# A change to a kernel

A Trainium2 kernel in raw Bass. Each change is traced through the code before it is run; then its result is given, and at the end why.

## The inputs

From the reference program:

~~~python
kernel_name = 'mk_early_fusion_d1_tok_img2048_r4_0b6e7c'
~~~

The reference program's inputs, by name, type and shape:

~~~text
x: float32 [8, 256, 64, 2]
txt: float32 [8, 128, 512]
L0_tok_log_dt: float32 [256]
L0_tok_B_ri: float32 [256, 64, 2]
L0_tok_inv_A_real: float32 [256, 64]
L0_tok_A_imag: float32 [256, 64]
L0_attn_Wq: float32 [512, 512]
L0_attn_Wk: float32 [128, 512]
L0_attn_Wv: float32 [128, 512]
L0_attn_Wo: float32 [512, 512]
L0_ffn_gate_w: float32 [64, 512]
L0_ffn_w_gate: float32 [64, 512, 352]
L0_ffn_w_up: float32 [64, 512, 352]
L0_ffn_w_down: float32 [64, 352, 512]
L0_ffn_sw_gate: float32 [512, 704]
L0_ffn_sw_up: float32 [512, 704]
L0_ffn_sw_down: float32 [704, 512]
~~~

## The kernel

This version passes the check below. Parts that the changes do not touch are left out, as marked.

~~~python
from contextlib import ExitStack
import numpy as np
import concourse.bass as bass
from concourse import mybir
F32 = mybir.dt.float32
F32R = mybir.dt.float32r
BF16 = mybir.dt.bfloat16
U32 = mybir.dt.uint32
ALU = mybir.AluOpType
ACT = mybir.ActivationFunctionType
AX = mybir.AxisListType
P = 128
def state_space_phase(nc, x, log_dt, B_ri, inv_A_real, A_imag, ident_in, h_dram, bulk,
                      Wq, Wk, Wv, Wo, gate_w, WxT, WoT, gwT):
    CH, H, N, _ = x.shape
    NA, STEP = h_dram.shape[1], h_dram.shape[3]
    HALF = H // 2
    CHUNK = 16
    NCHUNK = HALF // CHUNK
    QCH = 2 * CHUNK
    CA = CH * NA
    with ExitStack() as ctx:
        def sb(name, shape, dt=F32):
            return ctx.enter_context(nc.sbuf_tensor(name, shape, dt))
        def ps(name, shape, dt=F32):
            return ctx.enter_context(nc.psum_tensor(name, shape, dt))
        def sem(name):
            return ctx.enter_context(nc.semaphore(name))
        C = sb("ss_C", [P, CH, 2, N, 2])
        Bn = sb("ss_B", [P, 2, N, 2])
        ar = sb("ss_ar", [P, 2, N])
        ai = sb("ss_ai", [P, 2, N])
        dt = sb("ss_dt", [P, 2])
        ident = sb("ss_ident", [P, P])
        xr = sb("ss_xr", [P, 2, N])
        xi = sb("ss_xi", [P, 2, N])
        dr = sb("ss_dr", [P, 2, N])
        inv = sb("ss_inv", [P, 2, N])
        t1 = sb("ss_t1", [P, 2, N])
        t2 = sb("ss_t2", [P, 2, N])
        t3 = sb("ss_t3", [P, 2, N])
        zg = sb("ss_zg", [P, 4, 2, N])
# ... lines 43 to 55 stand in the diff
        D = Wq.shape[1]
        KC = D // P
        NE = gate_w.shape[0]
        weights = [(wm, o) for wm in (Wq, Wk, Wv, Wo) for o in range(wm.shape[0] // P)]
        NW = len(weights)
        NX = NW - Wo.shape[0] // P
        rows = bulk[:, 0:NW * D].rearrange("p (n d) -> p n d", n=NW)
        grow = bulk[0:NE, NW * D:(NW + 1) * D]
        passing = [C[:].rearrange("p c s n r -> p (c s n r)")[:, j * KC * P:(j + 1) * KC * P]
                   .rearrange("p (k o) -> p k o", k=KC) for j in range(2)]
        def halves(n):
            if n < NX:
                return [WxT[:, r, :, n * P:(n + 1) * P] for r in range(2)]
            return [WoT[:, r, :, (n - NX) * P:(n - NX + 1) * P] for r in range(2)]
        psT = ps("ss_psT", [P, 5, 4, P])
        psK = ps("ss_psK", [P, 2, 512])
        loaded = sem("ss_loaded")
        exps = sem("ss_exps")
        zg_ready = sem("ss_zg_ready")
        turned = sem("ss_turned")
# ... lines 76 to 81 stand in the diff
        dve_step = sem("ss_dve_step")
        w_loaded = sem("ss_w_loaded")
        w_turned = sem("ss_w_turned")
        w_passed = sem("ss_w_passed")
        w_hi_done = sem("ss_w_hi_done")
        w_lo_done = sem("ss_w_lo_done")
        block = ctx.enter_context(nc.Block())
        HPB = 512 // STEP
        NBANK = CHUNK // HPB
        @block.sync
        def _(sp):
            sp.dma_start(ar[:], inv_A_real.rearrange("(s p) n -> p s n", p=P)).then_inc(loaded, 16)
            sp.dma_start(ai[:], A_imag.rearrange("(s p) n -> p s n", p=P)).then_inc(loaded, 16)
            with nc.allow_non_contiguous_dma(reason="256 values of log_dt"):
                sp.dma_start(dt[:], log_dt.rearrange("(s p) -> p s", p=P)).then_inc(loaded, 16)
            sp.dma_start(Bn[:].rearrange("p s n r -> p s (n r)"),
                         B_ri.rearrange("(s p) n r -> p s (n r)", p=P)).then_inc(loaded, 16)
            sp.dma_start(ident[:], ident_in).then_inc(loaded, 16)
            for s in range(2):
                sp.dma_start(C[:, :, s].rearrange("p c n r -> p c (n r)"),
                             x[:, s * P:(s + 1) * P].rearrange("c p n r -> p c (n r)")).then_inc(loaded, 16)
            for n, (wm, o) in enumerate(weights):
                sp.dma_start(rows[:, n], wm[o * P:(o + 1) * P, :]).then_inc(w_loaded, 16)
            sp.dma_start(grow, gate_w).then_inc(w_loaded, 16)
            for k in range(NCHUNK):
                sp.wait_ge(evacuated, NBANK * (k + 1))
                for s in range(2):
                    h0 = s * HALF + k * CHUNK
                    sp.dma_start(h_dram[:, :, h0:h0 + CHUNK, :].rearrange("c a h b -> (c a) (h b)"),
                                 out[s * CA:(s + 1) * CA, k % 2].rearrange("p h b -> p (h b)"))\
                        .then_inc(stored[k % 2], 16)
            for j in range(2):
                sp.wait_ge(stored[j], 16 * 2 * NCHUNK // 2)
        @block.scalar
        def _(act):
            act.wait_ge(loaded, 16 * 7)
            nc.scalar.activation(ar[:], ar[:], ACT.Exp).then_inc(exps, 1)
            nc.scalar.activation(dt[:], dt[:], ACT.Exp).then_inc(exps, 1)
            act.wait_ge(e_read, 1)
            for n in range(NW):
                if n >= 2:
                    act.wait_ge(w_lo_done, n - 1)
                act.wait_ge(w_turned, n + 1)
                turned_block = psK[:, n % 2, :].rearrange("p (k o) -> p k o", k=KC)
                nc.scalar.activation(passing[n % 2], turned_block, ACT.Copy).then_inc(w_passed, 1)
                nc.scalar.activation(halves(n)[0], turned_block, ACT.Copy).then_inc(w_hi_done, 1)
# ... lines 128 to 133 stand in the diff
                for j in range(NBANK):
                    n = k * NBANK + j
# ... lines 136 to 141 stand in the diff
            def link(ins):
                chain[0] += 1
# ... lines 144 to 154 stand in the diff
                link(V.tensor_scalar(xi[:, s], ai[:, s], dt[:, s:s + 1], 0.5, ALU.mult, ALU.mult))
            V.tensor_scalar(dr[:], xr[:], -1.0, 1.0, ALU.mult, ALU.add)
            V.tensor_tensor(t1[:], xr[:], xr[:], ALU.mult)
            link(V.tensor_tensor(t2[:], xi[:], xi[:], ALU.mult))
            link(V.tensor_tensor(inv[:], dr[:], dr[:], ALU.mult))
            link(V.tensor_tensor(inv[:], inv[:], t2[:], ALU.add))
            link(V.reciprocal(inv[:], inv[:]))
            link(V.tensor_tensor(t1[:], t1[:], t2[:], ALU.add))
            link(V.tensor_scalar(t1[:], t1[:], -1.0, 1.0, ALU.mult, ALU.add))
            V.tensor_tensor(zg[:, 0], t1[:], inv[:], ALU.mult)
            link(V.scalar_tensor_tensor(out=zg[:, 1], in0=xi[:], scalar=2.0, in1=inv[:], op0=ALU.mult, op1=ALU.mult))
            for s in range(2):
                link(V.tensor_scalar(inv[:, s], inv[:, s], dt[:, s:s + 1], 2.0, ALU.mult, ALU.mult))
            V.tensor_tensor(t1[:], Bn[:, :, :, 0], dr[:], ALU.mult)
            V.tensor_tensor(t2[:], Bn[:, :, :, 1], xi[:], ALU.mult)
            V.tensor_tensor(t3[:], Bn[:, :, :, 0], xi[:], ALU.mult)
            link(V.tensor_tensor(xr[:], Bn[:, :, :, 1], dr[:], ALU.mult))
            V.tensor_tensor(t1[:], t1[:], t2[:], ALU.subtract)
            link(V.tensor_tensor(t3[:], t3[:], xr[:], ALU.add))
            V.tensor_tensor(zg[:, 2], t1[:], inv[:], ALU.mult)
            V.tensor_tensor(zg[:, 3], t3[:], inv[:], ALU.mult).then_inc(zg_ready, 1)
            dve.wait_ge(turned, 1)
            link(V.tensor_copy(zgT[:], psT[:, 0]))
            dve.wait_ge(turned, 2)
            Cr = psT[:, 1:3].rearrange("p u v h -> p (u v) h")
            Ci = psT[:, 3:5].rearrange("p u v h -> p (u v) h")
            g = [zgT[:, 2 + r:3 + r, :].to_broadcast([P, CH, HALF]) for r in range(2)]
            V.tensor_tensor(e[:, 0], Cr, g[0], ALU.mult)
            V.tensor_tensor(e[:, 1], Ci, g[1], ALU.mult)
            V.tensor_tensor(e[:, 2], Cr, g[1], ALU.mult)
            link(V.tensor_tensor(e[:, 3], Ci, g[0], ALU.mult))
            V.tensor_tensor(E[:, 0], e[:, 0], e[:, 1], ALU.subtract)
            link(V.scalar_tensor_tensor(out=E[:, 1], in0=e[:, 2], scalar=-1.0, in1=e[:, 3],
                                        op0=ALU.mult, op1=ALU.subtract))
            def squared(re, im, a, b):
                V.tensor_tensor(wt[:, 0], a, b, ALU.add)
# ... lines 191 to 214 stand in the diff
                V.tensor_tensor(o[1], u[0], v[1], ALU.mult)
                link(V.tensor_tensor(t[1], u[1], v[0], ALU.mult))
# ... lines 217 to 253 stand in the diff
                if k % 2 == 0:
# ... lines 255 to 265 stand in the diff
            G = nc.gpsimd
            for n in range(NW):
                pool.wait_ge(w_passed, n + 1)
                pool.wait_ge(w_hi_done, n + 1)
                hi, lo = halves(n)
                G.tensor_tensor(lo, passing[n % 2], hi, ALU.subtract).then_inc(w_lo_done, 1)
        @block.tensor
        def _(pe):
            T = nc.tensor
            pe.wait_ge(loaded, 16 * 7)
            for r in range(2):
                for c in range(CH):
                    m = T.transpose(psT[:, 1 + 2 * r + c // 4, c % 4, :], C[:, c, :, :, r].rearrange("p s n -> p (s n)"),
                                    ident[:])
            m.then_inc(e_read, 1)
            pe.wait_ge(zg_ready, 1)
            for j in range(4):
                m = T.transpose(psT[:, 0, j, :], zg[:, j].rearrange("p s n -> p (s n)"), ident[:])
            m.then_inc(turned, 2)
            pe.wait_ge(w_loaded, 16 * (NW + 1))
            for n in range(NW + 1):
                if n >= 2:
                    pe.wait_ge(w_hi_done, n - 1)
                for k in range(KC):
                    ks = slice(k * P, (k + 1) * P)
                    if n < NW:
                        m = T.transpose(psK[:, n % 2, ks], rows[:, n, ks], ident[:])
                    else:
                        m = T.transpose(psK[:, n % 2, k * NE:(k + 1) * NE], grow[:, ks], ident[0:NE, 0:NE])
                m.then_inc(w_turned, 1)
            pe.wait_ge(w_hi_done, NW + 1)
            for k in range(NCHUNK):
                pe.wait_ge(q_ready, k // 2 + 1)
                pe.wait_ge(p_ready, k + 1)
                for j in range(NBANK):
                    n = k * NBANK + j
                    if n >= 2:
# ... lines 303 to 314 stand in the diff
ROUTE_STEPS = 11
def shape_constants(B, SEQ, E, CAP):
    HD = 32
    NT = SEQ // P
    inv = (np.float32(1.0) / np.float32(10000.0) ** (np.arange(0, HD, 2, dtype=np.float32) / np.float32(HD))).astype(np.float32)
    f = np.arange(SEQ, dtype=np.float32)[:, None] * inv[None]
    emb = np.concatenate([f, f], axis=-1)
    sign = np.where(np.arange(HD) < HD // 2, -1.0, 1.0).astype(np.float32)
    tiles = lambda a: np.ascontiguousarray(a.reshape(NT, P, HD).transpose(1, 0, 2))
    t = np.arange(P)
    return {
        "cos": tiles(np.cos(emb).astype(np.float32)),
        "sin": tiles(np.sin(emb).astype(np.float32) * sign),
        "ident": np.eye(P, dtype=np.float32),
        "upper": np.stack([(t[:, None] < t[None]).astype(np.float32), np.ones((P, P), np.float32)], axis=1),
        "tok": (t[:, None] + P * np.arange(NT)[None]).astype(np.float32),
        "slot": np.stack([np.broadcast_to(np.arange(E, dtype=np.float32), (P, E)),
                          np.broadcast_to(CAP * np.arange(E, dtype=np.float32), (P, E))]),
        "empty": (B * SEQ + np.arange(E * CAP) % CAP).astype(np.uint32)[:, None],
    }
def wait(engine, semaphore, value):
    if type(value) is int and value <= 0:
        return
    engine.wait_ge(semaphore, value)
def wait_apart(engine, semaphore, value, carrier):
    if type(value) is int and value <= 0:
        return
    engine.wait_ge(semaphore, value)
    engine.sem_inc(carrier, 1)
def attention_phase(nc, h_dram, txt, tabs, WxT, WoT, gwT, acc, xrow, x2T_dram, slot_table, consts, bulk,
                    load_ahead):
    (cos_in, sin_in, ident_in, upper_in, tok_in, slot_in) = tabs
    B, NA, S0, STEP = h_dram.shape
    D = NA * STEP
    SEQ = S0 + txt.shape[1]
    NT = SEQ // P
    KC = D // P
    NH, NKV, HD = 16, 4, 32
    HT = NH + NKV
    REP = NH // NKV
    E, TOPK, CAP = 64, 6, 64
    SPLIT = 3 * HD
    QR = SPLIT + 1
    NSLOT = E * CAP
    RING = 2 * REP
    EPS = 1e-5
    with ExitStack() as ctx:
        def sb(name, shape, dt=F32):
            return ctx.enter_context(nc.sbuf_tensor(name, shape, dt))
        def sem(name):
            return ctx.enter_context(nc.semaphore(name))
        ident = sb("at_ident", [P, P])
        identb = sb("at_identb", [P, P], BF16)
        ones = sb("at_ones", [P, HD])
        upper = sb("at_upper", [P, 2, P], BF16)
        cos = sb("at_cos", [P, NT, HD])
        sin = sb("at_sin", [P, NT, HD])
        mhalf = sb("at_mhalf", [P, NT])
        xn = sb("at_xn", [P, NT, D])
        hr = sb("at_hr", [P, NT, D])
        bn = sb("at_bn", [P, NT, 6])
        mv = sb("at_mv", [P, NT, 2])
        ve = sb("at_ve", [P, NT])
        rstd = sb("at_rstd", [P, NT])
        shift = sb("at_shift", [P, NT])
        bn2 = sb("at_bn2", [P, NT, 6])
        mv2 = sb("at_mv2", [P, NT, 2])
        ve2 = sb("at_ve2", [P, NT])
        rstd2 = sb("at_rstd2", [P, NT])
        shift2 = sb("at_shift2", [P, NT])
        xT = sb("at_xT", [P, 2, KC, SEQ], F32R)
        oTs = sb("at_oTs", [P, 2, KC, SEQ], F32R)
        r1 = sb("at_r1", [P, 2, HT, HD])
        r2 = sb("at_r2", [P, 2, HT, HD])
        Q3 = sb("at_Q3", [P, NT, HT, QR])
        qb = sb("at_qb", [P, NT, 5, P], BF16)
        qbT = sb("at_qbT", [P, NT, 5, P], BF16)
        vn = sb("at_vn", [P, NT, NKV * HD])
        vv = sb("at_v", [P, NT, NKV * HD])
        QT = sb("at_QT", [QR, HT, SEQ], F32R)
# ... lines 395 to 421 left out
        names = """consts_in consts_ok ones_ok a_in r_in var_ready rstd_ready xn_ready x_turned xhi_ready
            xlo_ready q_ready kv_ready rope_q rope_mul rope_add v_copied v_moved q_hi q_lo qb_ready
# ... lines 424 to 429 left out
        (consts_in, consts_ok, ones_ok, a_in, r_in, var_ready, rstd_ready, xn_ready, x_turned, xhi_ready,
         xlo_ready, q_ready, kv_ready, rope_q, rope_mul, rope_add, v_copied, v_moved, q_hi, q_lo, qb_ready,
# ... lines 432 to 438 left out
        def wide(t):
            return t[:, :].rearrange("p (a e) -> p a e", a=1).to_broadcast([P, NT, E])
# ... lines 441 to 465 left out
        def _(sp):
# ... lines 467 to 469 left out
            def rows_in(dst, b, done):
                for s in range(S0 // P):
                    sp.dma_start(dst[:, s, :].rearrange("p (a b) -> p a b", a=NA),
# ... lines 473 to 502 left out
        def _(pe):
# ... lines 504 to 536 left out
            def values(b, n, j):
# ... lines 538 to 541 left out
                kt, sums = q % NT, q // NT
# ... lines 543 to 545 left out
                for jj in range(REP):
                    w = ones[:, :] if sums else vv[:, kt, HD * g:HD * (g + 1)]
                    m = T.matmul(ps[HD * jj:HD * (jj + 1), 3 + sums, 0:SEQ], w, PT[:, (REP * g + jj) % RING, kt, :],
# ... lines 549 to 551 left out
            def row_maximum(a, u):
# ... lines 553 to 557 left out
                rows = slice(HD * g, HD * (g + 1))
                T.matmul(ps[:, 5 + u % 2, 0:SEQ], qbT[rows, s, r, :], qbT[rows, :, 4, :],
                         start=True, stop=True).then_inc(raw_scores, 1)
            def next_sequence(a, n):
# ... lines 562 to 570 left out
                if n in (1, 3, 5):
# ... lines 572 to 576 left out
                    product(ps[:, 5, 0:NH * HD], xT, slice(s * P, (s + 1) * P), WxT, slice(0, NH * HD), KC)\
                        .then_inc(q_ready, 1)
                if n in (2, 4, 6):
# ... lines 580 to 582 left out
                    product(ps[:, 6, 0:2 * NKV * HD], xT, slice(s * P, (s + 1) * P), WxT,
                            slice(NH * HD, (NH + 2 * NKV) * HD), KC).then_inc(kv_ready, 1)
# ... lines 585 to 593 left out
            def sequence_before(c, n):
                if n in (7, 9, 11):
# ... lines 596 to 601 left out
                    product(ps[:, 7, :], oTs, slice(s * P, (s + 1) * P), WoT, slice(0, D), KC).then_inc(proj_done, 1)
# ... lines 603 to 732 left out
        def _(dve):
# ... lines 734 to 741 left out
            def link(ins, chain, total, seq, apart=False):
                done[chain] = done.get(chain, 0) + 1
                semaphore = {"stats": stats_step, "rows": row_step, "route": route_step}[chain]
                ins.then_inc(semaphore, 1)
                (wait_apart if apart else wait)(dve, semaphore, seq * total + done[chain],
                                                *((carried_dve,) if apart else ()))
# ... lines 748 to 755 left out
            def statistics(a):
# ... lines 757 to 759 left out
                link(ins, "stats", NSTAT, a, apart=True)
                for s in range(NT):
                    ins = V.bn_aggr(mv[:, s, :], bn[:, s, :])
                link(ins, "stats", NSTAT, a)
                V.tensor_scalar(shift[:], mv[:, :, 0], -1.0, None, ALU.mult)
                V.tensor_scalar(ve[:], mv[:, :, 1], EPS, None, ALU.add).then_inc(var_ready, 1)
            def next_sequence(a, n):
                if n == 0:
                    for k in range(KC):
                        wait(dve, xhi_ready, KC * a + k + 1)
                        V.tensor_tensor(xT[:, 1, k, :], ps[:, 5 + k % 2, 0:SEQ], xT[:, 0, k, :].bitcast(F32),
                                        ALU.subtract).then_inc(xlo_ready, 1)
                if n in (2, 4, 6):
                    s = n // 2 - 1
                    half = HD // 2
                    wait(dve, qb_ready, NT * a + s - 1)
                    wait(dve, q_lo, NT * a + s - 1)
                    for bank, h0, heads, ready, used in ((5, 0, NH, q_ready, rope_q), (6, NH, NKV, kv_ready, rope_mul)):
                        wait(dve, ready, NT * a + s + 1)
                        x = ps[:, bank, 0:heads * HD].rearrange("p (h d) -> p h d", d=HD)
                        h = slice(h0, h0 + heads)
                        V.tensor_tensor(r1[:, s % 2, h], x, cos[:, s:s + 1, :].to_broadcast([P, heads, HD]), ALU.mult)
                        V.tensor_tensor(r2[:, s % 2, h, 0:half], x[:, :, half:HD],
                                        sin[:, s:s + 1, 0:half].to_broadcast([P, heads, half]), ALU.mult)
                        V.tensor_tensor(r2[:, s % 2, h, half:HD], x[:, :, 0:half],
                                        sin[:, s:s + 1, half:HD].to_broadcast([P, heads, half]), ALU.mult)\
                            .then_inc(used, 1)
            def reciprocal(b, g, piece):
                if piece == 0:
                    wait(dve, pv_done, NKV * b + g + 1)
                q = slice(piece * P, (piece + 1) * P)
# ... lines 791 to 795 left out
            def sequence_before(c, n):
                if n in (8, 10, 12):
# ... lines 798 to 801 left out
                    V.tensor_tensor(hr[:, s, :], hr[:, s, :], ps[:, 7, :], ALU.add).then_inc(h2_ready, 1)
                if n == 12:
# ... lines 804 to 806 left out
                    link(ins, "rows", NROW, c, apart=True)
                    for s in range(NT):
                        ins = V.bn_aggr(mv2[:, s, :], bn2[:, s, :])
                    link(ins, "rows", NROW, c)
                    V.tensor_scalar(shift2[:], mv2[:, :, 0], -1.0, None, ALU.mult)
                    V.tensor_scalar(ve2[:], mv2[:, :, 1], EPS, None, ALU.add).then_inc(var2_ready, 1)
            def routing(c, n):
                def chain(ins, apart=False):
                    link(ins, "route", NROUTE, c, apart)
# ... lines 816 to 825 left out
                if n == 2:
                    for s in range(NT):
                        ins = V.tensor_tensor(
                            hot[:, s * TOPK:(s + 1) * TOPK, :],
                            iota[:, :].rearrange("p (a e) -> p a e", a=1).to_broadcast([P, TOPK, E]),
                            mf[:, s, 0:TOPK].rearrange("p (k a) -> p k a", a=1).to_broadcast([P, TOPK, E]), ALU.is_equal)
                    chain(ins)
                if n == 4:
                    chain(V.tensor_reduce(pos[:], hot[:].rearrange("p (s k) e -> p s e k", s=NT), AX.X, ALU.add))
# ... lines 835 to 841 left out
                if n == 6:
                    wait(dve, pos_ready, c + 1)
                    pp = ps[:, 7, 256:256 + NT * E].rearrange("p (s e) -> p s e", s=NT)
                    chain(V.tensor_tensor(pos[:], pp, wide(base), ALU.add))
                    V.tensor_scalar(over[:], pos[:], float(CAP), 65536.0, ALU.is_ge, ALU.mult)\
                        .then_inc(place_ready, 1)
                    chain(V.tensor_tensor(base[:], base[:], ps[:, 7, 256 + NT * E:256 + (NT + 1) * E], ALU.add))
                    dve.sem_inc(pos_read, 1)
                if n == 9:
                    wait(dve, slot_rows_ready, c + 1)
                    chain(V.tensor_reduce(sf[:], hv[:], AX.X, ALU.add))
# ... lines 853 to 855 left out
                    chain(V.tensor_scalar(tokf[:], tokf[:], float(SEQ), None, ALU.add))
                    dve.sem_inc(slots_ready, 1)
# ... lines 858 to 889 left out
        def _(pool):
# ... lines 891 to 894 left out
            def next_sequence(a, n):
                if n in (2, 4, 6):
                    s = n // 2 - 1
                    wait(pool, rope_mul, NT * a + s + 1)
                    G.tensor_tensor(r1[:, s % 2], r1[:, s % 2], r2[:, s % 2], ALU.add).then_inc(rope_add, 1)
                if n in (4, 6, 8):
# ... lines 901 to 903 left out
                    G.tensor_tensor(Q3[:, s, 0:NH, HD:2 * HD].bitcast(F32R), r1[:, s % 2, 0:NH],
                                    Q3[:, s, 0:NH, 0:HD], ALU.subtract)
                    G.tensor_tensor(Q3[:, s, NH:HT, 2 * HD:3 * HD].bitcast(F32R), r1[:, s % 2, NH:HT],
                                    Q3[:, s, NH:HT, 0:HD], ALU.subtract).then_inc(q_lo, 1)
# ... lines 908 to 913 left out
            def routing(c, n):
                if n == 6:
                    wait(pool, place_ready, c + 1)
                    G.tensor_tensor(pos[:], pos[:], wide(slot0), ALU.add).then_inc(slot_step, 1)
                    wait(pool, slot_step, 2 * c + 1)
                    G.tensor_tensor(pos[:], pos[:], over[:], ALU.add).then_inc(slot_step, 1)
                    wait(pool, slot_step, 2 * c + 2)
                    for s in range(NT):
                        ks = slice(s * TOPK, (s + 1) * TOPK)
                        ins = G.tensor_tensor(hv[:, ks, :], hot[:, ks, :],
                                              pos[:, s:s + 1, :].to_broadcast([P, TOPK, E]), ALU.mult)
# ... lines 925 to 933 left out
            def body(b, nxt, main, prev, prev2):
# ... lines 935 to 943 left out
                for n in range(SLOTS):
# ... lines 945 to 950 left out
                    if main and n in SPLIT_SLOTS:
                        g = SPLIT_SLOTS.index(n)
                        wait(pool, ohi_ready, NKV * b + g + 1)
                        G.tensor_tensor(oTs[:, 1, g, :], oT[:, g % 2, :], oTs[:, 0, g, :].bitcast(F32),
                                        ALU.subtract).then_inc(olo_ready, 1)
            iterations(pool, body)
            pool.wait_ge(scattered, 16 * NT * TOPK * B)
def shared_chunks(IS):
    SC = (IS + P - 1) // P
# ... lines 960 to 964 left out
def load_shared_weights(sp, bulk, staged, sw_gate, sw_up, sw_down):
    D, IS = sw_gate.shape
    KC = D // P
    SC, SW, SO = shared_chunks(IS)
    stage, staged_d = shared_weights_places(bulk, KC, IS, max(SW), SC, D)
    for j, w in enumerate((sw_gate, sw_up)):
# ... lines 971 to 975 left out
def experts_phase(nc, acc, xrow, x2T_dram, slot_table, w_gate, w_up, w_down, sw_gate, sw_up, sw_down, ident_in, bulk,
                  staged):
    E, D, I = w_gate.shape
    IS = sw_gate.shape[1]
    NSEQ, _, KC, SEQ = x2T_dram.shape
    CAP = slot_table.shape[0] // E
# ... lines 982 to 987 left out
    SC, SW, SO = shared_chunks(IS)
    SM = max(SW)
    assert Q == 4 and SC == 2 * (Q - 1) and NT == 3
    with ExitStack() as ctx:
        def sb(name, shape, dt=F32):
            return ctx.enter_context(nc.sbuf_tensor(name, shape, dt))
        def sem(name):
            return ctx.enter_context(nc.semaphore(name))
# ... lines 996 to 1001 left out
        NW = 4 * KC * I
        wgu = [sb("mo_wgu", [P, 2, 2, KC, I])[:],
               bulk[:, 0:NW].rearrange("p (e g k i) -> p e g k i", e=2, g=2, k=KC)]
        wd = [sb("mo_wd", [P, 2, IC, D])[:],
              bulk[:, NW:NW + 2 * IC * D].rearrange("p (e c d) -> p e c d", e=2, c=IC)]
# ... lines 1007 to 1010 left out
        hs = sb("mo_hs", [SM, 2, SC, SEQ], F32R)
        ssil = sb("mo_ssil", [SM, SEQ])
        sh = sb("mo_sh", [SM, 2, SEQ])
        so = sb("mo_so", [P, NT, D])
# ... lines 1015 to 1067 left out
        def last(i):
            return type(i) is int and i == NSEQ - 1
        @block.sync
        def _(sp):
# ... lines 1072 to 1078 left out
            def body(i):
                for q in range(Q):
# ... lines 1081 to 1091 left out
                    for e in range(2):
                        for g, w in enumerate((w_gate, w_up)):
# ... lines 1094 to 1105 left out
        def _(pe):
# ... lines 1107 to 1122 left out
            def shared_out(i, s):
# ... lines 1124 to 1128 left out
                for c in range(SC):
                    for xa, wa in ((0, 0), (0, 1), (1, 0)):
                        m = M.matmul(ps[:, 7, :], hs[0:SW[c], xa, c, s * P:(s + 1) * P], sd[0:SW[c], wa, c, :],
# ... lines 1132 to 1181 left out
        def _(act):
# ... lines 1183 to 1199 left out
            def hi_shared(i, c):
# ... lines 1201 to 1204 left out
                A.activation(hs[0:SW[c], 0, c, :], sh[0:SW[c], c % 2, :], ACT.Copy).then_inc(s_hi_done, 1)
            def body(i):
                for q in range(Q):
# ... lines 1208 to 1210 left out
                    if q == Q - 1 and not last(i):
# ... lines 1212 to 1226 left out
        def _(dve):
            V = nc.vector
            V.memset(zeros[:], 0.0).then_inc(zeros_set, 1)
            for g in range(2):
                dve.wait_ge(shi_done, g + 1)
                V.tensor_tensor(sgu[:, 1, g].rearrange("p k i -> p (k i)"), stage[g],
                                sgu[:, 0, g].bitcast(F32).rearrange("p k i -> p (k i)"), ALU.subtract)\
                    .then_inc(slo_done, 1)
            dve.wait_ge(shi_done, 3)
            for c in range(SC):
                m = V.tensor_tensor(sd[0:SW[c], 1, c], staged_d[0:SW[c], c * D:(c + 1) * D],
                                    sd[0:SW[c], 0, c].bitcast(F32), ALU.subtract)
            m.then_inc(slo_done, 1)
            def split_x2(i):
                dve.wait_ge(x2hi_ready, i + 1)
                V.tensor_tensor(x2s[:, 1], x2[:], x2s[:, 0].bitcast(F32), ALU.subtract).then_inc(x2lo_ready, 1)
# ... lines 1243 to 1249 left out
            def lo_shared(i, c):
                n = SC * i + c
                dve.wait_ge(s_hi_done, n + 1)
                V.tensor_tensor(hs[0:SW[c], 1, c, :], sh[0:SW[c], c % 2, :], hs[0:SW[c], 0, c, :].bitcast(F32),
                                ALU.subtract).then_inc(s_lo_done, 1)
# ... lines 1255 to 1258 left out
            def body(i):
                for q in range(Q):
# ... lines 1261 to 1279 left out
                    if q == Q - 1:
                        out_shared(i, 1)
                        if not last(i):
# ... lines 1283 to 1299 left out
        def _(pool):
# ... lines 1301 to 1303 left out
            def add_pair(n, p, jy, qix):
                for e in range(2):
                    wait(pool, added, 16 * (n + e))
                    wait_apart(pool, (ya_ready, yb_ready)[e], p + 1, carried)
                    G.indirect_dma_start(acc, bass.IndirectOffsetOnAxis(ap=scatter_ix[:, qix, e:e + 1], axis=0),
                                         y[:, jy, e, :], None, compute_op=ALU.add).then_inc(added, 16)
            def add_shared(n, i):
                pool.wait_ge(so_ready, NT * (i + 1))
                pool.wait_ge(added, 16 * n)
                G.dma_start(acc[bass.ds(i * SEQ, SEQ), :].rearrange("(s p) d -> p s d", p=P), so[:],
                            accum_op=ALU.add).then_inc(added, 16)
# ... lines 1315 to 1343 left out
def build(nc, a, out):
    B, S0, _, _ = a["x"].shape
    S1, D = a["txt"].shape[1:]
    SEQ = S0 + S1
    E = a["L0_ffn_gate_w"].shape[0]
    CAP = out.shape[0] - B * SEQ
    KC = D // P
    STEP = 64
    h = nc.dram_tensor("tokens_h", (B, D // STEP, S0, STEP), F32).ap()
    xrow = nc.dram_tensor("rows_scores", (B * SEQ + CAP, D + E), F32).ap()
    x2T = nc.dram_tensor("rows_turned", (B, P, KC, SEQ), F32).ap()
    table = nc.dram_tensor("slot_table", (E * CAP, 1), U32).ap()
    shared = [a["L0_ffn_sw_" + w] for w in ("gate", "up", "down")]
    with ExitStack() as outer:
        bulk = outer.enter_context(nc.sbuf_tensor("bulk", [P, 2 * 4 * (SEQ // P) * SEQ], F32))
        staged = [outer.enter_context(nc.semaphore("staged_" + w)) for w in ("gate_up", "down")]
        with ExitStack() as ctx:
# ... lines 1361 to 1367 left out
            attention_phase(nc, h, a["txt"], [a[w] for w in ("cos", "sin", "ident", "upper", "tok", "slot")],
                            WxT, WoT, gwT, out, xrow, x2T, table, a["empty"], bulk,
                            lambda sp: load_shared_weights(sp, bulk, staged, *shared))
        experts_phase(nc, out, xrow, x2T, table, *[a["L0_ffn_w_" + w] for w in ("gate", "up", "down")],
                      *shared, a["ident"], bulk, staged)
def kernel(**inputs):
# ... lines 1374 to 1377 left out
    SEQ = S0 + inputs["txt"].shape[1]
    D = inputs["txt"].shape[2]
    CAP = 64
# ... lines 1381 to 1389 left out
~~~

## The check

Each version is built for the chip and then run in the instruction-level simulator with its race detector on. The run must end, and the outputs must be finite and agree with the reference within bounds. A version can fail by a data race, a semaphore race, a deadlock, NaN or inf, wrong values, a read of memory that it has not written, or a refusal by the build. The simulator fills memory that was never written with NaN and refuses most reads of bytes that still belong to an earlier tile. The race detector takes semaphore waits and drains, with what follows from them, as order. Queue order serves between TensorE's matmuls and transposes, except in the row-tile case below; on another engine it does not order a compute instruction's write after an earlier compute instruction's read, whatever the distance. It also counts as data races, when nothing orders them, two engines on one PSUM bank and 32-partition quadrant, reads included; two matmuls from different row tiles of one tiling mode into one bank and quadrant; and two Pool instructions in which different Q7 cores both read or both write the same 16 partitions, the cores being counted from each operand's start partition. A wait on an engine's compute instruction covers its earlier compute instructions. Most reads of SBUF or PSUM bytes last written under another tensor's name are refused, padding included.

## Change 1, to the kernel above

~~~diff
--- before.py
+++ after.py
@@ -43,13 +43,13 @@
         zgT = sb("ss_zgT", [P, 4, HALF])
         E = sb("ss_E", [P, 2, CH, HALF])
         e = sb("ss_e", [P, 4, CH, HALF])
-        nr2 = sb("ss_nr2", [P, HALF])
-        w = sb("ss_w", [P, 2, 2, HALF])
-        wt = sb("ss_wt", [P, 3, HALF])
-        Za = sb("ss_Za", [P, 2, 2, HALF, NA])
-        beta = sb("ss_beta", [P, HALF, STEP + 1])
-        alpha = sb("ss_alpha", [P, 2, QCH, STEP])
-        coef = sb("ss_coef", [P, 2, HALF])
+        wt = sb("ss_wt", [P, 2, HALF])
+        zp = sb("ss_zp", [P, 5, 2, HALF])
+        Za = sb("ss_Za", [P, 2, HALF, NA])
+        Qm = sb("ss_Q", [P, 2, HALF, STEP])
+        squares = sb("ss_squares", [P, 2 * HALF * STEP // 8])
+        squares16 = squares[:].rearrange("p (r h b) -> p r h b", r=2, h=HALF)
+        squares32 = squares[:].rearrange("p (j r h b) -> p j r h b", j=2, r=2, h=QCH)
         bt = e[:].rearrange("p t c h -> p (t c h)")
         Pm = bulk[:, 0:8 * CHUNK * CA].rearrange("p (j t h q) -> p j t h q", j=2, t=4, h=CHUNK)
         out = sb("ss_out", [P, 2, CHUNK, STEP])
@@ -76,6 +76,8 @@
         e_read = sem("ss_e_read")
         p_ready = sem("ss_p_ready")
         q_ready = sem("ss_q_ready")
+        q_half = sem("ss_q_half")
+        q_squared = sem("ss_q_squared")
         multiplied = sem("ss_multiplied")
         evacuated = sem("ss_evacuated")
         stored = [sem(f"ss_stored{j}") for j in range(2)]
@@ -128,6 +130,18 @@
             act.wait_ge(w_turned, NW + 1)
             nc.scalar.activation(gwT[:], psK[:, NW % 2, 0:KC * NE].rearrange("p (k e) -> p k e", k=KC), ACT.Copy)\
                 .then_inc(w_hi_done, 1)
+            act.wait_ge(q_half, 1)
+            for r in range(2):
+                m = nc.scalar.activation(squares16[:, r], Qm[:, r, :, STEP // 8:STEP // 4], ACT.Square)
+            m.then_inc(q_squared, 1)
+            act.wait_ge(q_half, 2)
+            def last_squares(q):
+                hs = slice(q * QCH, (q + 1) * QCH)
+                for r in range(2):
+                    m = nc.scalar.activation(squares32[:, q % 2, r], Qm[:, r, hs, STEP // 4:STEP // 2], ACT.Square)
+                m.then_inc(q_squared, 1)
+            last_squares(0)
+            last_squares(1)
             for k in range(NCHUNK):
                 if k >= 2:
                     act.wait_ge(stored[k % 2], 16 * 2 * (k // 2))
@@ -136,6 +150,9 @@
                     act.wait_ge(multiplied, n + 1)
                     nc.scalar.activation(out[:, k % 2, j * HPB:(j + 1) * HPB, :].rearrange("p h b -> p (h b)"),
                                          psK[:, n % 2, :], ACT.Copy).then_inc(evacuated, 1)
+                if k % 2 == 1 and k // 2 + 2 < HALF // QCH:
+                    act.wait_ge(q_ready, k // 2 + 1)
+                    last_squares(k // 2 + 2)
         @block.vector
         def _(dve):
             chain = [0]
@@ -144,11 +161,9 @@
                 ins.then_inc(dve_step, 1)
                 dve.wait_ge(dve_step, chain[0])
             V = nc.vector
-            V.memset(beta[:, :, 0:1], 0.0)
-            V.memset(beta[:, :, 1:2], 1.0)
-            V.memset(alpha[:, :, :, 0:1], 1.0)
-            V.memset(Za[:, 0, 0, :, 0:1], 1.0)
-            V.memset(Za[:, 0, 1, :, 0:1], 0.0)
+            for table in (Qm, Za):
+                V.memset(table[:, 0, :, 0:1], 1.0)
+                V.memset(table[:, 1, :, 0:1], 0.0)
             dve.wait_ge(exps, 2)
             for s in range(2):
                 V.tensor_scalar(xr[:, s], ar[:, s], dt[:, s:s + 1], -0.5, ALU.mult, ALU.mult)
@@ -191,24 +206,19 @@
                 V.tensor_tensor(wt[:, 1], a, b, ALU.subtract)
                 link(V.scalar_tensor_tensor(out=im, in0=a, scalar=2.0, in1=b, op0=ALU.mult, op1=ALU.mult))
                 link(V.tensor_tensor(re, wt[:, 0], wt[:, 1], ALU.mult))
-            zr, zi = zgT[:, 0], zgT[:, 1]
-            V.tensor_tensor(wt[:, 0], zr, zr, ALU.mult)
-            link(V.tensor_tensor(wt[:, 1], zi, zi, ALU.mult))
-            link(V.scalar_tensor_tensor(out=nr2[:], in0=wt[:, 0], scalar=-1.0, in1=wt[:, 1],
-                                        op0=ALU.mult, op1=ALU.subtract))
-            a, b = zr, zi
-            for k in range(6):
-                last = k == 5
-                re, im = [(Za[:, 0, r, :, 1] if last else w[:, k % 2, r]) for r in range(2)]
-                squared(re, im, a, b)
-                a, b = re, im
+            power = [[zgT[:, r] for r in range(2)]] + [[zp[:, i, r] for r in range(2)] for i in range(5)]
+            for r in range(2):
+                V.tensor_copy(Qm[:, r, :, 1], power[0][r])
+            for i in range(5):
+                squared(power[i + 1][0], power[i + 1][1], power[i][0], power[i][1])
+            squared(Za[:, 0, :, 1], Za[:, 1, :, 1], power[5][0], power[5][1])
             n = 2
             while n < NA:
-                squared(Za[:, 0, 0, :, n], Za[:, 0, 1, :, n], Za[:, 0, 0, :, n // 2], Za[:, 0, 1, :, n // 2])
+                squared(Za[:, 0, :, n], Za[:, 1, :, n], Za[:, 0, :, n // 2], Za[:, 1, :, n // 2])
                 m = n - 1
-                u = [Za[:, 0, r, :, n:n + 1].to_broadcast([P, HALF, m]) for r in range(2)]
-                v = [Za[:, 0, r, :, 1:n] for r in range(2)]
-                o = [Za[:, 0, r, :, n + 1:2 * n] for r in range(2)]
+                u = [Za[:, r, :, n:n + 1].to_broadcast([P, HALF, m]) for r in range(2)]
+                v = [Za[:, r, :, 1:n] for r in range(2)]
+                o = [Za[:, r, :, n + 1:2 * n] for r in range(2)]
                 t = [bt[:, j * 1024:j * 1024 + HALF * m].rearrange("p (h a) -> p h a", a=m) for j in range(2)]
                 V.tensor_tensor(o[0], u[0], v[0], ALU.mult)
                 V.tensor_tensor(t[0], u[1], v[1], ALU.mult)
@@ -217,37 +227,44 @@
                 V.tensor_tensor(o[0], o[0], t[0], ALU.subtract)
                 link(V.tensor_tensor(o[1], o[1], t[1], ALU.add))
                 n *= 2
-            z = [q.rearrange("p (h a) -> p h a", a=1).to_broadcast([P, HALF, NA]) for q in (zr, zi)]
-            t = [bt[:, j * 1024:(j + 1) * 1024].rearrange("p (h a) -> p h a", a=NA) for j in range(2)]
-            V.tensor_tensor(Za[:, 1, 0], Za[:, 0, 0], z[0], ALU.mult)
-            V.tensor_tensor(t[0], Za[:, 0, 1], z[1], ALU.mult)
-            V.tensor_tensor(Za[:, 1, 1], Za[:, 0, 0], z[1], ALU.mult)
-            link(V.tensor_tensor(t[1], Za[:, 0, 1], z[0], ALU.mult))
-            V.tensor_tensor(Za[:, 1, 0], Za[:, 1, 0], t[0], ALU.subtract)
-            V.tensor_tensor(Za[:, 1, 1], Za[:, 1, 1], t[1], ALU.add)
-            def beta_level(K, hs, count):
+            def products(hs, old, new, z, count):
                 nh = hs.stop - hs.start
-                b_of = beta[:, hs]
-                aK = coef[:, 0, hs]
-                link(V.tensor_tensor(aK, nr2[:, hs], b_of[:, :, K - 1], ALU.mult))
-                cA = aK.rearrange("p (h a) -> p h a", a=1).to_broadcast([P, nh, count])
-                cB = b_of[:, :, K:K + 1].to_broadcast([P, nh, count])
-                tA, tB = [bt[:, j * 2048:j * 2048 + nh * count].rearrange("p (h a) -> p h a", a=count) for j in range(2)]
-                V.tensor_tensor(tA, b_of[:, :, 1:count + 1], cA, ALU.mult)
-                link(V.tensor_tensor(tB, b_of[:, :, 2:count + 2], cB, ALU.mult))
-                link(V.tensor_tensor(b_of[:, :, K + 1:K + 1 + count], tA, tB, ALU.add))
-            link(V.tensor_scalar(beta[:, :, 2], zr, 2.0, None, ALU.mult))
-            for K in (2, 3, 5, 9):
-                beta_level(K, slice(0, HALF), K - 1)
+                t = [bt[:, j * 2048:j * 2048 + nh * count].rearrange("p (h a) -> p h a", a=count) for j in range(2)]
+                zb = [a[:, hs].rearrange("p (h a) -> p h a", a=1).to_broadcast([P, nh, count]) for a in z]
+                a = [Qm[:, r, hs, old] for r in range(2)]
+                o = [Qm[:, r, hs, new] for r in range(2)]
+                V.tensor_tensor(o[0], a[0], zb[0], ALU.mult)
+                V.tensor_tensor(t[0], a[1], zb[1], ALU.mult)
+                V.tensor_tensor(o[1], a[0], zb[1], ALU.mult)
+                link(V.tensor_tensor(t[1], a[1], zb[0], ALU.mult))
+                return o, t
+            def sums(o, t):
+                V.tensor_tensor(o[0], o[0], t[0], ALU.subtract)
+                return V.tensor_tensor(o[1], o[1], t[1], ALU.add)
+            def even_powers(squared, hs, n):
+                a = [Qm[:, r, hs, n // 2:n] for r in range(2)]
+                o = [Qm[:, r, hs, n:2 * n:2] for r in range(2)]
+                V.tensor_tensor(o[0], squared[:, 0], squared[:, 1], ALU.subtract)
+                V.scalar_tensor_tensor(out=o[1], in0=a[0], scalar=2.0, in1=a[1], op0=ALU.mult, op1=ALU.mult)
+            every = slice(0, HALF)
+            for i in range(1, 4):
+                n = 2 ** i
+                m = link(sums(*products(every, slice(0, n), slice(n, 2 * n), power[i], n)))
+            dve.sem_inc(q_half, 1)
+            n = STEP // 4
+            odd = products(every, slice(1, n, 2), slice(n + 1, 2 * n, 2), power[4], n // 2)
+            sums(*odd)
+            dve.wait_ge(q_squared, 1)
+            even_powers(squares16, every, n)
+            dve.drain()
+            dve.sem_inc(q_half, 1)
             def basis(q):
                 hs = slice(q * QCH, (q + 1) * QCH)
-                beta_level(17, hs, 16)
-                beta_level(33, hs, STEP - 34)
-                if q >= 2:
-                    dve.wait_ge(multiplied, NBANK * 2 * (q - 1))
-                V.tensor_tensor(alpha[:, q % 2, :, 1:STEP], beta[:, hs, 0:STEP - 1],
-                                nr2[:, hs].rearrange("p (h a) -> p h a", a=1).to_broadcast([P, QCH, STEP - 1]),
-                                ALU.mult).then_inc(q_ready, 1)
+                n = STEP // 2
+                odd = products(hs, slice(1, n, 2), slice(n + 1, 2 * n, 2), power[5], n // 2)
+                dve.wait_ge(q_squared, q + 2)
+                even_powers(squares32[:, q % 2], hs, n)
+                sums(*odd).then_inc(q_ready, 1)
             dve.wait_ge(w_turned, NW + 1)
             for k in range(NCHUNK):
                 hs = slice(k * CHUNK, (k + 1) * CHUNK)
@@ -255,11 +272,14 @@
                     basis(k // 2)
                 if k >= 2:
                     dve.wait_ge(multiplied, NBANK * (k - 1))
-                for t in range(4):
-                    eb = E[:, t % 2, :, hs].rearrange("p c (h a) -> p h c a", a=1).to_broadcast([P, CHUNK, CH, NA])
-                    zb = Za[:, t // 2, t % 2, hs].rearrange("p h (c a) -> p h c a", c=1)\
-                        .to_broadcast([P, CHUNK, CH, NA])
-                    m = V.tensor_tensor(Pm[:, k % 2, t].rearrange("p h (c a) -> p h c a", c=CH), eb, zb, ALU.mult)
+                for t, (er, zr) in enumerate(((0, 0), (1, 1), (0, 1), (1, 0))):
+                    eb = E[:, er, :, hs].rearrange("p c (h a) -> p h c a", a=1).to_broadcast([P, CHUNK, CH, NA])
+                    zb = Za[:, zr, hs].rearrange("p h (c a) -> p h c a", c=1).to_broadcast([P, CHUNK, CH, NA])
+                    o = Pm[:, k % 2, t].rearrange("p h (c a) -> p h c a", c=CH)
+                    if t == 2:
+                        m = V.scalar_tensor_tensor(out=o, in0=eb, scalar=-1.0, in1=zb, op0=ALU.mult, op1=ALU.mult)
+                    else:
+                        m = V.tensor_tensor(o, eb, zb, ALU.mult)
                 m.then_inc(p_ready, 1)
         @block.gpsimd
         def _(pool):
@@ -303,12 +323,10 @@
                         pe.wait_ge(evacuated, n - 1)
                     for i in range(HPB):
                         h = j * HPB + i
-                        hq = (k % 2) * CHUNK + h
                         for t in range(4):
                             for s in range(2):
                                 half = slice(64 * s, 64 * s + 64)
-                                basis = (alpha[half, k // 2 % 2, hq, :] if t < 2
-                                         else beta[half, k * CHUNK + h, 0:STEP])
+                                basis = Qm[half, t // 2, k * CHUNK + h, :]
                                 m = T.matmul(psK[half, n % 2, i * STEP:(i + 1) * STEP],
                                              Pm[half, k % 2, t, h, :], basis, start=(t == 0), stop=(t == 3))
                     m.then_inc(multiplied, 1)
~~~

### Trace

1. Hunks in order.
 - Allocations: `nr2`, `w`, `beta`, `alpha`, `coef` go. `wt` shrinks, `Za` loses one axis, and `zp`, `Qm`, `squares` arrive with two views.
 - Semaphores `q_half` and `q_squared`.
 - Scalar engine: squares of `Qm` slices into `squares16` and `squares32`, then `last_squares` inside the chunk loop.
 - Vector engine: memsets for `Qm` and `Za`, a `power` list, new `products`, `sums`, `even_powers`, `basis`, with scratch in `bt` (which is `e`).
 - `Pm`: four products, with the sign moved to t = 2.
 - Matmul: the moving operand becomes `Qm[half, t // 2, ...]`.

2. Sizes. "256 values of log_dt" gives H = 256 and HALF = 128. The eight `(u v)` blocks give CH = 8, the old `1024` scratch gives NA = 8, and the 64-row halves give N = 64. STEP = 64, CHUNK = 16, QCH = 32, NCHUNK = 8, HPB = 8, NBANK = 2.

3. Space. Removed: 512 + 2048 + 1536 + 16384 + 33280 + 16384 + 1024 = 71168 bytes per partition. Added: 1024 + 5120 + 8192 + 65536 + 8192 = 88064. Growth is 16896.
 Printed tensors alive in this phase come to about 176 kB: `bulk` 36864, `C` 8192, `e` 16384, `E` 8192, `out` 8192, the small ones, and the new 88064. `WxT`, `WoT` and `gwT` are allocated in lines left out. At 4 bytes, and two halves for `WxT` and `WoT`, they would add about 42 kB, for about 218 kB. The Trainium skill's SBUF page gives 224 KiB active and about 208 KiB after the descriptor scratch. The hidden widths and the builder's exact limit decide this, so the total stays an open risk, not a finding.

4. Are the powers right? `power` holds z, z^2, z^4, z^8, z^16, z^32, and `Za[..., 1]` gets z^64. In the loop i = 1, 2, 3, n = 2, 4, 8, so `Qm` columns 0..n-1 times z^n fill n..2n-1, reaching column 15. For n = 16, `slice(1, 16, 2)` times z^16 gives columns 17, 19..31, a count of 8. The evens 16, 18..30 come from columns 8..15 squared. For n = 32 the odd count is 16 and the evens come from 16..31. Every column 0..63 is filled once. Values close.

5. Signs. The old `alpha` was minus |z|^2 times beta, with four products. Now t = 0, 1 use `Qm[..., 0]` with E0·Zr and E1·Zi. t = 2, 3 use `Qm[..., 1]` with -E0·Zi and E1·Zr. With `E[:, 1]` = -(e2 + e3), the minus imaginary part, Re((E0 - iE1)(Zr + iZi)(Qr + iQi)) = (E0Zr + E1Zi)Qr - (E0Zi - E1Zr)Qi. That is exactly the four terms, so the signs close.

6. First handoff to the scalar engine. The third `link(sums(...))` waits on `dve_step`, then `dve.sem_inc(q_half, 1)`; all columns 0..15 are complete. ACT waits for 1 and reads columns 8:16 into `squares16`, 2 × 128 × 8 = 2048 elements, which is the whole tensor. `m.then_inc(q_squared, 1)` sits on the second Square. DVE waits for 1 before reading. Closed.

7. Second handoff. `dve.drain()` precedes the second `q_half` increment, so columns 16..31 and the reads of `squares16` are finished. ACT waits for 2, then overwrites the same bytes as `squares32`. `last_squares(0)` and `(1)` fill slots 0 and 1, bringing `q_squared` to 3. `basis(q)` waits for q + 2: 2, 3, 4, 5. After k = 1 ACT waits `q_ready` 1 and refills slot 0 for q = 2; after k = 3 it waits 2 and refills slot 1. The increment on the last `sums` covers the earlier `even_powers` reads. Closed.

8. Deadlock? `basis(2)` at k = 4 needs `q_squared` 4, which ACT produces after evacuating k = 1. That needs only `p_ready` 2 and `q_ready` 1, both before k = 4. `basis(3)` needs 5, after k = 3. ACT's opening wait for `q_half` precedes the chunk loop, and DVE gets there without ACT beyond `q_squared` 1. No cycle.

9. Operand legality. The new VectorE and ScalarE operands are fp32 in SBUF, starting at partition 0 for all 128 rows. The matmul keeps the row halves 0 and 64, and its column halves match. `Qm` is written once per column, so the removed `multiplied` wait for `alpha` needs no successor.

10. Scratch `bt` on the vector queue: is a write to `t` ever placed after an unwaited read? Early levels end in `link(sums(...))`. The n = 16 level ends in `dve.drain()`. In `basis(0)`, `products` writes `bt[:, 0:512]` and `bt[:, 2048:2560]`, and `link` completes them. Then `sums(*odd).then_inc(q_ready, 1)` reads both. That last call has no `link` and no DVE wait.

11. DVE after `basis(0)`. k = 0: four `Pm` products, then `p_ready`. k = 1: no `basis`, and `if k >= 2` is false, so four more products with no wait. k = 2: `basis(k // 2)` stands before `dve.wait_ge(multiplied, NBANK * (k - 1))`. Inside `basis(1)`, `V.tensor_tensor(t[0], a[1], zb[1], ALU.mult)` writes `bt[:, 0:512]`, and the linked product writes `bt[:, 2048:2560]`, all before the first wait: the `link` wait follows those writes and `q_squared` 3 follows that.

12. Could some other wait cover the reads? Between the `sums` of `basis(0)` and these writes DVE executes only `tensor_tensor` and `scalar_tensor_tensor` instructions. Queue order remains, with eight instructions in between, but the check states that queue order on an engine other than TensorE does not order a write after an earlier read, whatever the distance. The same bytes are read and written, so the pair is unordered on every schedule.

13. Remaining trips. Before `basis(2)`, at k = 3, DVE waits `multiplied` 4, which follows chunks 0 and 1 and therefore only `q_ready` 1; the `sums` of `basis(1)` stay uncovered. The race repeats there.

14. Forecast. The algebra, semaphore counts and squares ring hold. If the build finds room, the unwaited reuse of `bt` from `basis(0)` to `basis(1)` is reported as a data race on every schedule. Lack of space would come earlier, but it depends on lines left out and on the exact limit, so it ranks as the alternative.

Verdict before the run: it fails with a data race (chance of passing: 7 in 100).

### Result

The version was refused by the build.

~~~text
AssertionError: scalar_tensor_tensor: in0 lowers to [[2048, 128], [1, 16], [128, 8], [0, 8]], which has 3 free dimensions of more than one element; the compiler back end takes at most two besides the partition dimension (contiguous dimensions merge: slice or rearrange the operand so that they do, or issue one scalar_tensor_tensor per outer index) (the compiler back end: "ScalarTensorTensor instruction requires 2D or 3D inputs")
  line 1405, in kernel: build(nc, aps, out)
  line 1383, in build: state_space_phase(nc, a["x"], *[a["L0_tok_" + w] for w in ("log_dt", "B_ri", "inv_A_real", "A_imag")],
  line 156, in state_space_phase: @block.vector
  line 280, in _: m = V.scalar_tensor_tensor(out=o, in0=eb, scalar=-1.0, in1=zb, op0=ALU.mult, op1=ALU.mult)
~~~

## Trying a fix

The build refuses `in0` of the new `scalar_tensor_tensor` at t = 2. `eb` steps 16 values of h by 1, 8 of c by 128 (HALF) and 8 of a by 0. These do not merge, giving three free dimensions where two are allowed; [2048, 128] is the partition dimension. The change set this off by moving the sign to t = 2. The other printed calls have at most two. A repair must supply -E0·Zi through `tensor_tensor`: one negated E0, made once. Slot `e[:, 3]` suits it without new space: later scratch reaches only bt 0 to 1407 and 2048 to 3071. The refusal also hid the race of steps 10 to 13: each later `basis` rewrites `bt` without waiting for the previous `sums`. It must wait for `q_ready` first.

~~~diff
--- before.py
+++ after.py
@@ -202,4 +202,5 @@
             link(V.scalar_tensor_tensor(out=E[:, 1], in0=e[:, 2], scalar=-1.0, in1=e[:, 3],
                                         op0=ALU.mult, op1=ALU.subtract))
+            V.tensor_scalar(e[:, 3], E[:, 0], -1.0, None, ALU.mult)
             def squared(re, im, a, b):
                 V.tensor_tensor(wt[:, 0], a, b, ALU.add)
@@ -262,4 +263,6 @@
                 hs = slice(q * QCH, (q + 1) * QCH)
                 n = STEP // 2
+                if q >= 1:
+                    dve.wait_ge(q_ready, q)
                 odd = products(hs, slice(1, n, 2), slice(n + 1, 2 * n, 2), power[5], n // 2)
                 dve.wait_ge(q_squared, q + 2)
@@ -274,11 +277,9 @@
                     dve.wait_ge(multiplied, NBANK * (k - 1))
                 for t, (er, zr) in enumerate(((0, 0), (1, 1), (0, 1), (1, 0))):
-                    eb = E[:, er, :, hs].rearrange("p c (h a) -> p h c a", a=1).to_broadcast([P, CHUNK, CH, NA])
+                    ev = e[:, 3, :, hs] if t == 2 else E[:, er, :, hs]
+                    eb = ev.rearrange("p c (h a) -> p h c a", a=1).to_broadcast([P, CHUNK, CH, NA])
                     zb = Za[:, zr, hs].rearrange("p h (c a) -> p h c a", c=1).to_broadcast([P, CHUNK, CH, NA])
                     o = Pm[:, k % 2, t].rearrange("p h (c a) -> p h c a", c=CH)
-                    if t == 2:
-                        m = V.scalar_tensor_tensor(out=o, in0=eb, scalar=-1.0, in1=zb, op0=ALU.mult, op1=ALU.mult)
-                    else:
-                        m = V.tensor_tensor(o, eb, zb, ALU.mult)
+                    m = V.tensor_tensor(o, eb, zb, ALU.mult)
                 m.then_inc(p_ready, 1)
         @block.gpsimd
~~~

All four `Pm` products become `tensor_tensor`, whose operand form the earlier kernel already used. The negation follows the link after both `E` writes, and later links complete it before any `Pm` read; no scratch touches `e[:, 3]` again. Waiting for `q_ready` at q covers both `sums` reads of the previous basis and cannot deadlock, as DVE itself issued that increment. No space or count changes. Risk remains in rounding of the new powers and in another hidden build limit. Chance of passing: 85 in 100.

The patched version passed the check.

The run confirms that the patched version builds and passes, though it was not run on a chip. The patch cures the refused operand. The `bt` wait was never tested alone, so the race it addresses, though it follows from the code, was not observed. Going through `tensor_tensor` was one way and not a necessity, as the try put it: the message also allows one `scalar_tensor_tensor` per outer index. The patch gives up the negation fused into t = 2 for one extra instruction, and adds one wait to each `basis` after the first.

## Why change 1 failed

The rule comes from the message: `scalar_tensor_tensor` takes at most two free dimensions of more than one element after contiguous ones merge. `tensor_tensor` is accepted with three, as the same broadcast form in the old loop shows. Before the change the `Pm` products went through `tensor_tensor` alone, because the minus sign was already carried by the factors; the rule never met this operand.

On a chip. The build refuses this version, so no program exists and nothing reaches a chip.

The trace in hindsight. Step 9 stopped short. Its sentence "The new VectorE and ScalarE operands are fp32 in SBUF, starting at partition 0 for all 128 rows." holds, but under the heading of legality it tested only dtype, memory and partitions and never counted free dimensions. The shape `[P, CHUNK, CH, NA]` was printed, while the `scalar_tensor_tensor` calls of the passing kernel, on `xi[:]`, `e[:, 2]` and the like, have at most two. The exact limit appears only in the message.

The race of steps 10 to 13 holds on the code: nothing orders the last `sums` of one basis before the next basis writes `bt`. Only the eight of step 12 is a miscount: it counts the `Pm` products and leaves out the product into `Qm` that precedes the first write to `bt`. Nothing turns on it. No run of the failing version shows it, because the build ended first. The patched version adds `dve.wait_ge(q_ready, q)` for q of at least 1, which orders exactly that pair; its pass agrees with the finding without proving it. Step 14 and the verdict named the wrong first failure: they let the race hang on space alone ("If the build finds room"), while the build had room and refused an operand's shape before any race could be reported.

To carry over. When a change adds a `scalar_tensor_tensor` or reshapes an operand of one, write out each operand's free dimensions after slicing and broadcasting, merge the contiguous ones, and count those left that have more than one element: the message allows two.
